# A change to a kernel

A Trainium2 kernel in raw Bass. Each change is traced through the code before it is run; then its result is given, and at the end why.

## The inputs

From the reference program:

~~~python
kernel_name = 'mk_vit_tower_cls_d1_tok_img768_r4_720362'
~~~

The reference program's inputs, by name, type and shape:

~~~text
x: float32 [16, 3, 96, 96]
cls_tok: float32 [1, 1, 192]
L0_tok_W_emb: float32 [768, 192]
L0_tok_b_emb: float32 [192]
L0_tok_pos_embedding: float32 [1, 37, 192]
L0_tok_cls_token: float32 [1, 1, 192]
L0_attn_qkv_w: float32 [576, 192]
L0_attn_out_w: float32 [192, 192]
L0_attn_anchor_q: float32 [1, 12, 192]
L0_attn_w_local: float32 []
L0_attn_w_stride: float32 []
L0_attn_w_global: float32 []
L0_ffn_Wg: float32 [192, 8]
L0_ffn_W1: float32 [8, 192, 768]
L0_ffn_b1: float32 [8, 768]
L0_ffn_W2: float32 [8, 768, 192]
L0_ffn_b2: float32 [8, 192]
~~~

## The kernel

This version passes the check below. Parts that the changes do not touch are left out, as marked.

~~~python
from contextlib import ExitStack
import numpy as np
import concourse.bass as bass
from concourse import mybir
F32 = mybir.dt.float32
F32R = mybir.dt.float32r
I32 = mybir.dt.int32
U32 = mybir.dt.uint32
ALU = mybir.AluOpType
ACT = mybir.ActivationFunctionType
AX = mybir.AxisListType
IMAGES = 16
CH, SIDE, PATCH = 3, 96, 16
GRID = SIDE // PATCH
D = 192
SEQ = GRID * GRID + 2
TOK = IMAGES * SEQ
PER = 3
GTOK = PER * SEQ
GROUPS = -(-IMAGES // PER)
HALF = D // 2
HEADS, HD = 12, 16
HH = HEADS // 2
ANCH = 12
HA = HH * ANCH
WIN, STRIDE = 12, 3
KS = 4
KCH = CH * PATCH * PATCH // 128
E, DF = 8, 768
FCH = DF // 128
TOP = 2
SLOTS = 128
REGION = -(-TOK // SLOTS)
EXTRA = (TOP * TOK - 1) // SLOTS
TILES = E + EXTRA
EMPTY = E * REGION
ROW = D + 2
PASS = DF // 2
AHEAD = 4
WARM = 10
HEAD = 128
TAIL = D - HEAD
BIAS_LO = 96
END = BIAS_LO + 1
NS = 6
EPS_LN = 1e-5
EPS_DEN = 1e-6
ROWS = IMAGES * GRID
def group(g):
    n = min(PER, IMAGES - PER * g)
    return g * GTOK, n * SEQ, n
CONSTS = {
    "ident": (128, 128),
    "band": (GTOK + 1, GTOK),
    "blk": (HALF, HALF),
    "ablk": (HA, HALF),
    "vmask": (GTOK, 2 * PER),
    "strided": (GTOK, GTOK),
    "tri": (GTOK, E * E),
    "before": (GTOK, GTOK),
    "region": (GTOK, E),
    "number": (128, GROUPS + 1),
    "repeat": (SEQ, GTOK),
    "expert": (1, E),
    "full": (1, E * (REGION - 1)),
    "tile": (1, EXTRA * E),
}
OFF = {}
_at = 0
for _n, (_p, _c) in CONSTS.items():
    OFF[_n] = _at
    _at += _c
CONST_COLS = _at
def constants():
    c = np.zeros((128, CONST_COLS), np.float32)
    def put(name, a):
        p, n = CONSTS[name]
        c[:p, OFF[name]:OFF[name] + n] = a.reshape(p, n)
    put("ident", np.eye(128))
    j, s = np.arange(GTOK)[:, None], np.arange(GTOK)[None, :]
    same = j // SEQ == s // SEQ
    band = same & (j >= s - WIN // 2) & (j < s + WIN - WIN // 2)
    pos = np.arange(GTOK) % SEQ
    padded = np.maximum(0, WIN // 2 - pos) + np.maximum(0, pos + (WIN - WIN // 2) - SEQ)
    put("band", np.concatenate([band, padded[None]], 0))
    h = np.arange(HALF) // HD
    put("blk", h[:, None] == h[None, :])
    put("ablk", (np.arange(HA) // ANCH)[:, None] == h[None, :])
    img = (np.arange(GTOK) // SEQ)[:, None] == np.arange(PER)[None, :]
    strided = img & ((np.arange(GTOK) % SEQ % STRIDE) == 0)[:, None]
    put("vmask", np.stack([strided, img], 1))
    put("strided", same & ((np.arange(GTOK) % SEQ % STRIDE) == 0)[:, None])
    e = np.arange(E)
    put("tri", np.broadcast_to((e[:, None] > e[None, :])[None], (GTOK, E, E)))
    put("before", j < s)
    put("region", np.broadcast_to(e * REGION * SLOTS, (GTOK, E)))
    put("number", np.concatenate([np.arange(128)[:, None] + np.arange(GROUPS) * GTOK,
                                  np.arange(128)[:, None] + TOK], 1))
    put("repeat", np.arange(SEQ)[:, None] == (np.arange(GTOK) % SEQ)[None, :])
    put("expert", e)
    put("full", np.broadcast_to(np.arange(1, REGION) * SLOTS, (E, REGION - 1)))
    put("tile", np.broadcast_to(np.arange(EXTRA)[:, None], (EXTRA, E)))
    return c
def build(nc, x, cls_tok, w_emb, b_emb, pos_emb, cls0, qkv_w, out_w, anchor_q, w_loc, w_str, w_glo,
          wg, w1, b1, w2, b2, consts, out):
    sent = nc.dram_tensor("sent", (EMPTY + 1, SLOTS, ROW), F32).ap()
    sums = nc.dram_tensor("sums", (TOK + SLOTS, D), F32).ap()
    halves = nc.dram_tensor("halves", (2, E, DF), F32).ap()
    with ExitStack() as ctx:
        def pool(stack):
            def sb(name, shape, dt=F32):
                return stack.enter_context(nc.sbuf_tensor(name, shape, dt))
            return sb
        def sem(name):
            return ctx.enter_context(nc.semaphore(name))
        ps = [ctx.enter_context(nc.psum_tensor(f"ps{i}", [128, 512], F32)) for i in range(8)]
        sb = pool(ctx)
        cst = sb("cst", [128, CONST_COLS])
        h = sb("h", [GTOK, GROUPS, D])
        stats = sb("stats", [GTOK, GROUPS, 6])
        mv = sb("mv", [GTOK, GROUPS, 2])
        rstd = sb("rstd", [GTOK, GROUPS])
        epsv = sb("epsv", [GTOK, 1])
        ones = sb("ones", [GTOK, 128])
        lead = sb("lead", [1, 1])
        row = sb("row", [GTOK, GROUPS, TOP, ROW])
        blank = sb("blank", [SLOTS, ROW])
        wgs = sb("wgs", [HALF, 2, E])
        b2s = sb("b2s", [E, D])
        x2T = sb("x2T", [HALF, 2, 2, GTOK])
        own = sb("own", [1, E], I32)
        woT = sb("woT", [HALF, 2, D])
        oT = sb("oT", [HALF, 2, 2, GTOK])
        comb = sb("comb", [GTOK, GROUPS, E])
        pair = sb("pair", [GTOK, GROUPS, TOP, E])
        rank = sb("rank", [GTOK, E])
        cmpa = sb("cmpa", [GTOK, E, E])
        cmpb = sb("cmpb", [GTOK, E, E])
        sel = sb("sel", [GTOK, GROUPS, TOP, E])
        both = sb("both", [GTOK, GROUPS, E])
# ... lines 141 to 163 left out
        XW = PER * (GTOK + SEQ)
# ... lines 165 to 217 left out
        def const(name):
            p, n = CONSTS[name]
            return cst[:p, OFF[name]:OFF[name] + n]
# ... lines 221 to 227 left out
        before = const("before")
# ... lines 229 to 252 left out
        pe_weights_turned = sem("pe_weights_turned")
# ... lines 254 to 318 left out
        ac_weights = sem("ac_weights")
# ... lines 320 to 322 left out
        ac_v = sem("ac_v")
        ac_keys_turned = sem("ac_keys_turned")
        ac_local_queries = sem("ac_local_queries")
        ac_strided_queries = sem("ac_strided_queries")
# ... lines 327 to 349 left out
        def patches_of(wh, k):
            return xT[:, k, :].rearrange("p (b s) -> p b s", s=SEQ)[:, :, 2:SEQ].rearrange(
                "p b (i w) -> p w i b", w=GRID)[:, 3 * wh:3 * wh + 3]
        def patch_rows(c, wh):
            return xr[:, 3 * wh:3 * wh + 3, c * PATCH:(c + 1) * PATCH, :]
        def image_rows(c, wh):
            return ximg[:, c, :, 3 * PATCH * wh:3 * PATCH * (wh + 1)].rearrange("p y (w x) -> p w y x", x=PATCH)
        def load_rows(engine, c, i):
            engine.dma_start(ximg[i * IMAGES:(i + 1) * IMAGES, c].rearrange("p y w -> p (y w)"),
                             x.rearrange("b c (i y) w -> c i b (y w)", y=PATCH)[c, i]).then_inc(x_in[c], 16)
        def turned(u):
            return ps[u % 4][:, 0:3 * ROWS].rearrange("p (w i b) -> p w i b", w=3, b=IMAGES)
        def own_columns(g, kind, imgs):
            return qx[:, g % 2, kind].rearrange("p i (b x) -> p i b x", x=GTOK + SEQ)[:, :, 0:imgs, 0:SEQ]
        def xhat_bank(g):
            return ps[7] if g >= 4 else ps[g % 2]
        def by_image(bank, n, imgs):
            return bank.rearrange("p (i t) -> p i t", i=2)[:, :, 0:n].rearrange("p i (b s) -> p i b s", s=SEQ)
        w1lo = w1s[:].bitcast(F32R)
        def patches_over(engine):
            engine.wait_ge(pe_patch_turned, 2 * KCH)
        def turning_over(engine):
            engine.wait_ge(pe_weights_turned, 6)
            engine.wait_ge(pe_base, 1)
        def embedding_over(engine):
            engine.wait_ge(pe_embedded, GROUPS)
        def attention_over(engine):
            engine.wait_ge(pe_heads, GROUPS)
        @block.sync
        def _(sp):
            for c in range(CH):
                if c == CH - 1:
                    sp.dma_start(wemb[:], w_emb.rearrange("(k p) c -> p k c", p=128)).then_inc(wemb_in, 16)
                for i in range(GRID):
                    if i % 3 < 2:
                        load_rows(sp, c, i)
            sp.dma_start(cst[:, 128:], consts[:, 128:]).then_inc(consts_in, 16)
            sp.wait_ge(dv_posb_zero, 1)
            sp.dma_start(posa[0:1, :], cls_tok.rearrange("a b d -> (a b) d")).then_inc(pos_in, 16)
            sp.dma_start(posa[1:SEQ, :], pos_emb[0]).then_inc(pos_in, 16)
            sp.dma_start(posb[1:2, :], cls0.rearrange("a b d -> (a b) d")).then_inc(pos_in, 16)
            sp.dma_start(posb[2:SEQ, :], b_emb.partition_broadcast(SEQ - 2)).then_inc(pos_in, 16)
            sp.dma_start(qkvw[:], qkv_w.rearrange("(r p) c -> p r c", p=HALF)).then_inc(qkvw_in, 16)
            sp.dma_start(outw[:], out_w.rearrange("(r p) c -> p r c", p=HALF)).then_inc(outw_in, 16)
            sp.dma_start(wgs[:], wg.rearrange("(i p) e -> p i e", p=HALF)).then_inc(wg_in, 16)
            sp.dma_start(b2s[:], b2).then_inc(wg_in, 16)
            sp.wait_ge(x_in[CH - 1], 16 * GRID)
            sp.wait_ge(wemb_in, 16)
            sp.dma_start(b1s[:], b1).then_inc(b1_in, 16)
            sp.dma_start(w1s[TAIL:END, :, 1, :], b1.partition_broadcast(END - TAIL)).then_inc(b1_in, 16)
            for e in range(0, E, 2):
                sp.dma_start(w1s[:, e:e + 2, 0], w1[e:e + 2, 0:HEAD].rearrange("e p f -> p e f")).then_inc(w1_in, 16)
                sp.dma_start(w1s[0:TAIL, e:e + 2, 1], w1[e:e + 2, HEAD:D].rearrange("e p f -> p e f")).then_inc(w1_in, 16)
            sp.wait_ge(gp_blank, 1)
            sp.dma_start(sent.rearrange("r p c -> p r c"),
                         blank[:].unsqueeze(1).broadcast_to([SLOTS, EMPTY + 1, ROW])).then_inc(sent_blank, 16)
            sp.dma_start(sums[TOK:], blank[:, 0:D]).then_inc(sums_in, 16)
            def load_w2(e):
                sp.dma_start(w2s[:, e], w2[e].rearrange("(k p) c -> p k c", p=128)).then_inc(w2_in, 16)
            for e in range(AHEAD):
                load_w2(e)
            sp.wait_ge(gp_bias_split, 2)
            sp.wait_ge(b1_in, 32)
            sp.dma_start(halves[0], b1hi[:].bitcast(F32)).then_inc(bias_out, 16)
            sp.dma_start(halves[1], b1lo[:].bitcast(F32)).then_inc(bias_out, 16)
            sp.wait_ge(bias_out, 32)
            sp.dma_start(w1s[TAIL:TAIL + 1, :, 1, :], halves[0:1]).then_inc(bias_in, 16)
            sp.dma_start(w1s[BIAS_LO:END, :, 1, :], halves[1:2]).then_inc(bias_in, 16)
            attention_over(sp)
            for e in range(AHEAD, E):
                load_w2(e)
            def repeat_high(e):
                sp.wait_ge(ac_w1_high, e + 1)
                sp.dma_start(w1hi[TAIL:128, e, 1, :].bitcast(F32), w1hi[0:TAIL, e, 1, :].bitcast(F32)).then_inc(dup_in, 16)
            for e in range(E - 2):
                repeat_high(e)
            sp.wait_ge(sent_in, 16 * TOP * GROUPS)
            def load_tile(j):
                if j < E:
                    source = sent[j * REGION]
                else:
                    place_of = sp.value_load(tab[0:1, 1, j - E:j - E + 1], min_val=0, max_val=EMPTY)
                    source = sent[bass.ds(place_of, 1)].rearrange("r p c -> (r p) c")
                sp.dma_start(xs[:, j % NS, 0:D], source[:, 0:D]).then_inc(xs_in[j % NS], 16)
                sp.dma_start(xs[:, j % NS, D:], source[:, HEAD:]).then_inc(xs_in[j % NS], 16)
            for j in range(NS):
                load_tile(j)
            for g in range(GROUPS):
                t0, n, _ = group(g)
                sp.wait_ge(dv_first, g + 1)
                sp.dma_start(sums[t0:t0 + n, :], first[0:n, g, :]).then_inc(sums_in, 16)
            for e in range(E - 2, E):
                repeat_high(e)
            sp.wait_ge(dv_tab, 1)
            for j in range(NS, TILES):
                sp.wait_ge(pe_tile_turned, j - NS + 1)
                sp.wait_ge(added, 16 * (j - NS + 1))
                load_tile(j)
            sp.wait_ge(added, 16 * TILES)
            flat = out.rearrange("b s d -> (b s) d")
            sp.dma_start(flat.rearrange("(q r) c -> q (r c)", q=IMAGES),
                         sums[0:TOK].rearrange("(q r) c -> q (r c)", q=IMAGES)).then_inc(out_done, 16)
            sp.wait_ge(out_done, 16)
        @block.tensor
        def _(pe):
            pe.wait_ge(dv_one, 1)
            for n in range(WARM):
                pe.matmul(ps[4][:, 0:128], ones[:], ones[:], start=True, stop=True)
            pe.wait_ge(ident_in, 16)
            def turn_patches(k):
                for wh in range(2):
                    u = 2 * k + wh
                    if wh:
                        pe.wait_ge(ac_patch_rows, k // 2 + 1)
                    else:
                        pe.wait_ge(dv_patch_rows, k // 2 + 1)
                    if u >= 4:
                        pe.wait_ge(ac_patches if wh else dv_patches, k - 1)
                    for w in range(3):
                        last = pe.transpose(ps[u % 4][:, w * ROWS:(w + 1) * ROWS],
                                            xr[:, 3 * wh + w, 8 * k:8 * k + 8, :].rearrange("p y x -> p (y x)"),
                                            ident[0:ROWS, 0:ROWS])
                    last.then_inc(pe_patch_turned, 1)
            def embed_part(g, k):
                t0, n, _ = group(g)
                ins = pe.matmul(ps[6 + g % 2][0:n, 0:D], xT[:, k, t0:t0 + n], wemb[:, k, :],
                                start=(k == 0), stop=(k == KCH - 1))
                if k == KCH - 1:
                    ins.then_inc(pe_embedded, 1)
            def first_parts(k):
                if k == 0:
                    pe.wait_ge(wemb_in, 16)
                    pe.wait_ge(dv_class_zero, 1)
                pe.wait_ge(dv_patches, k + 1)
                pe.wait_ge(ac_patches, k + 1)
                for g in range(2):
                    embed_part(g, k)
            for k in range(KCH):
                turn_patches(k)
                if k >= 2:
                    first_parts(k - 2)
            first_parts(KCH - 2)
            first_parts(KCH - 1)
            pe.wait_ge(consts_in, 16)
            pe.wait_ge(pos_in, 64)
            for k, part in enumerate((posa, posb)):
                last = pe.matmul(ps[5][0:GTOK, 0:D], const("repeat"), part[:], start=(k == 0), stop=(k == 1))
            last.then_inc(pe_base, 1)
            def turn_projections():
                pe.wait_ge(qkvw_in, 16)
                pe.wait_ge(ac_base, 1)
                for i in range(2):
                    for r3 in range(2):
                        for r in range(3):
                            last = pe.transpose(ps[2 + 2 * i + r3][0:HALF, r * HALF:(r + 1) * HALF],
                                                qkvw[:, 3 * r3 + r, i * HALF:(i + 1) * HALF], ident[0:HALF, 0:HALF])
                        last.then_inc(pe_weights_turned, 1)
            def turn_anchors():
                pe.wait_ge(outw_in, 16)
                pe.wait_ge(ac_weights, 3)
                for i in range(2):
                    for r in range(2):
                        last = pe.transpose(ps[4][0:HALF, (2 * i + r) * HALF:(2 * i + r + 1) * HALF],
                                            outw[:, r, i * HALF:(i + 1) * HALF], ident[0:HALF, 0:HALF])
                last.then_inc(pe_weights_turned, 1)
                pe.wait_ge(gp_anchors, 2)
                pe.wait_ge(ac_weights, 4)
                for i in range(2):
                    anchors = aqT[:, i].rearrange("p h d -> p (h d)")
                    pe.transpose(ps[5][0:HALF, i * HA:(i + 1) * HA], anchors, ident[0:HA, 0:HA])
                    last = pe.matmul(ps[5][0:GTOK, 160 + i * HALF:160 + (i + 1) * HALF], ones[0:HA, 0:GTOK], anchors,
                                     start=True, stop=True)
                last.then_inc(pe_weights_turned, 1)
            def embed(g):
                pe.wait_ge(dv_embedded, g - 1)
                for k in range(KCH):
                    embed_part(g, k)
            def xhat_turn(g):
                t0, n, _ = group(g)
                pe.wait_ge(dv_xhat, g + 1)
                if g >= 4:
                    pe.wait_ge(dv_embedded, GROUPS)
                    pe.wait_ge(ac_xhat_turned, g)
                elif g >= 2:
                    pe.wait_ge(ac_xhat_turned, g - 1)
                for i in range(2):
                    last = pe.transpose(xhat_bank(g)[0:HALF, i * GTOK:i * GTOK + n],
                                        xn[0:n, g, i * HALF:(i + 1) * HALF], ident[0:n, 0:n])
                last.then_inc(pe_xhat_turned, 1)
            turn_projections()
            xhat_turn(0)
            def project_qkv(g):
                t0, n, _ = group(g)
                if g == 0:
                    pe.wait_ge(ac_weights, 4)
                pe.wait_ge(ac_xhat_turned, g + 1)
                if g >= 2:
                    pe.wait_ge(ac_strided_queries, g - 1)
                elif g == 1:
                    pe.wait_ge(dv_features, 1)
                if g >= 1:
                    pe.wait_ge(ac_keys_turned, g)
                for i in range(2):
                    last = pe.matmul(ps[2][0:n, 0:2 * D], xhT[:, i, t0:t0 + n], wT[:, i, 0:2 * D],
                                     start=(i == 0), stop=(i == 1))
                last.then_inc(pe_qk, 1)
                for i in range(2):
                    last = pe.matmul(ps[3][0:n, 0:D], xhT[:, i, t0:t0 + n], wT[:, i, 2 * D:3 * D],
                                     start=(i == 0), stop=(i == 1))
                last.then_inc(pe_v, 1)
            def project_out(g):
                t0, n, _ = group(g)
                pe.wait_ge(ac_heads, g + 1)
                pe.wait_ge(ac_from_anchors, min(g + 2, GROUPS))
                for i in range(2):
                    last = pe.matmul(ps[0][0:n, 0:D], oT[:, g % 2, i, 0:n], woT[:, i, :], start=(i == 0), stop=(i == 1))
                last.then_inc(pe_projected, 1)
            def outputs(g, i):
                t0, n, imgs = group(g)
                w = max(n, HALF)
                pe.wait_ge(dv_keys_values, 4 * g + 4)
                pe.wait_ge(dv_windows, 4 * g + 4)
                pe.wait_ge(gp_head_values, HH * (g + 1))
                pe.wait_ge(ac_from_anchors, g + 1)
                if g >= 1:
                    pe.wait_ge(ac_heads, g)
                else:
                    pe.wait_ge(ac_xhat_turned, GROUPS)
                o = ps[7][0:HALF, i * GTOK:i * GTOK + w]
                for hh in range(HH):
                    pe.matmul(o, vexp[0:n, g % 2, i * HH + hh, :], at[0:n, g % 2, i * HH + hh, 0:w],
                              start=(hh == 0), stop=False, skip_group_check=True)
                for kind in range(2):
                    for b in range(imgs):
                        last = pe.matmul(o, kvb[:, g % 2, i, kind * PER + b, :],
                                         qx[:, g % 2, kind, i, b * GTOK:b * GTOK + w],
                                         start=False, stop=(kind == 1 and b == imgs - 1), skip_group_check=True)
                if i == 1:
                    last.then_inc(pe_heads, 1)
            def key_sums(g):
                t0, n, _ = group(g)
                pe.wait_ge(dv_features, g + 1)
                if g >= 1:
                    pe.wait_ge(dv_key_sums, g)
                else:
                    pe.wait_ge(ac_weights, 6)
                pe.matmul(ps[4][0:n, 0:D], band[:, 0:n], ktok[:, g % KS, :], start=True, stop=True)
                pe.matmul(ps[4][0:n, D:2 * D], strided[0:n, 0:n], ktok[0:n, g % KS, :], start=True, stop=True).then_inc(pe_key_sums, 1)
            def turn_keys(g):
                t0, n, _ = group(g)
                pe.wait_ge(ac_v, g + 1)
                for i in range(2):
                    last = pe.transpose(ps[3][0:HALF, i * GTOK:i * GTOK + n], ktok[0:n, g % KS, i * HALF:(i + 1) * HALF],
                                        ident[0:n, 0:n])
                last.then_inc(pe_keys_turned, 1)
            def turn_queries(g):
                t0, n, imgs = group(g)
                pe.wait_ge(dv_queries, g + 1)
                pe.wait_ge(dv_features, min(g + 2, GROUPS))
                for kind in range(2):
                    for i in range(2):
                        c = (2 * kind + i) * GTOK
                        last = pe.transpose(ps[2][0:HALF, c:c + n], qsc[0:n, g % 2, kind, i * HALF:(i + 1) * HALF],
                                            ident[0:n, 0:n])
                last.then_inc(pe_queries_turned, 1)
                if g == 0:
                    pe.wait_ge(ac_xhat_turned, 4)
                if g >= 4:
                    pe.wait_ge(dv_logits, g - 3)
                for i in range(2):
                    last = pe.transpose(ps[1][0:HALF, i * GTOK:i * GTOK + n], qsc[0:n, g % 2, 2, i * HALF:(i + 1) * HALF],
                                        ident[0:n, 0:n])
                last.then_inc(pe_queries_turned, 1)
            def through_anchors(g):
                t0, n, imgs = group(g)
                pe.wait_ge(ac_global_queries, g + 1)
                pe.wait_ge(dv_image_sums, g + 1)
                if g == 0:
                    pe.wait_ge(ac_xhat_turned, 3)
                if g >= 1:
                    pe.wait_ge(ac_from_anchors, g)
                if g >= 2:
                    pe.wait_ge(dv_h2, g - 1)
                for i in range(2):
                    pe.matmul(ps[0][0:HA, i * GTOK:i * GTOK + n], aq[:, i, :], qgT[:, g % 2, i, 0:n],
                              start=True, stop=True)
                for i in range(2):
                    last = pe.matmul(ps[0][0:HA, 256 + i * PER:256 + i * PER + imgs], aq[:, i, :], ksum[:, g, i, 0:imgs],
                                     start=True, stop=True)
                last.then_inc(pe_on_anchors, 1)
            def keys_values(g, m):
                t0, n, imgs = group(g)
                i, kind = m // 2, m % 2
                pe.wait_ge(gp_masked_values, 2 * g + i + 1)
                if 4 * g + m >= 1:
                    pe.wait_ge(dv_keys_values, 4 * g + m)
                pe.matmul(ps[5][0:HALF, 0:imgs * HALF], ktok[0:n, g % KS, i * HALF:(i + 1) * HALF],
                          vm[0:n, g % 2, i, kind * PER:kind * PER + imgs, :],
                          start=True, stop=True).then_inc(pe_keys_values, 1)
            def scores(g, m):
                t0, n, _ = group(g)
                i = m // 2
                pe.wait_ge(ac_keys_turned, g + 1)
                pe.wait_ge(ac_local_queries, g + 1)
                if 4 * g + m >= 1:
                    pe.wait_ge(dv_windows, 4 * g + m)
                else:
                    pe.wait_ge(dv_embedded, GROUPS)
                pe.matmul(ps[6][0:n, 0:3 * n], kT[:, g % 3, i, 0:n],
                          qlb[:, g % 2, i, 3 * (m % 2):3 * (m % 2) + 3, 0:n],
                          start=True, stop=True).then_inc(pe_scores, 1)
            def from_anchors(g):
                t0, n, _ = group(g)
                pe.wait_ge(dv_anchored, 2 * (g + 1))
                for i in range(2):
                    last = pe.matmul(ps[0][0:HALF, i * GTOK:i * GTOK + n], aqT[:, i].rearrange("p h d -> p (h d)"),
                                     qas[:, g % 2, i, 0:n], start=True, stop=True)
                last.then_inc(pe_from_anchors, 1)
            def x2_turn(g):
                t0, n, _ = group(g)
                pe.wait_ge(dv_x2, g + 1)
                pe.wait_ge(ac_global_queries, min(g + 4, GROUPS))
                if g >= 1:
                    pe.wait_ge(dv_logits, g)
                for i in range(2):
                    last = pe.transpose(ps[1][0:HALF, i * GTOK:i * GTOK + n],
                                        row[0:n, g, 0, i * HALF:(i + 1) * HALF], ident[0:n, 0:n])
                last.then_inc(pe_x2_turned, 1)
            def logits(g):
                t0, n, _ = group(g)
                pe.wait_ge(ac_x2_turned, g + 1)
                for i in range(2):
                    last = pe.matmul(ps[1][0:n, 256:256 + E], x2T[:, g % 2, i, 0:n], wgs[:, i, :],
                                     start=(i == 0), stop=(i == 1))
                last.then_inc(pe_logits, 1)
            def places(g):
                t0, n, _ = group(g)
                pe.wait_ge(dv_both, 2 * g + 2)
                pe.wait_ge(dv_key_sums, GROUPS)
                if g >= 1:
                    pe.wait_ge(dv_places, g)
                pe.matmul(ps[4][0:n, 0:E], before[0:n, 0:n], both[0:n, g, :], start=True, stop=False)
                pe.matmul(ps[4][0:n, 0:E], ones[:, 0:n], run[:, g, :], start=False, stop=True).then_inc(pe_places, 1)
            def turn_combine(gs):
                pe.wait_ge(dv_combine, gs[-1] + 1)
                if gs[0] == 0:
                    pe.wait_ge(dv_keys_values, 4 * GROUPS)
                else:
                    pe.wait_ge(ac_combine_turned, 1)
                for g in gs:
                    n = group(g)[1]
                    last = pe.transpose(ps[5][0:E, (g - gs[0]) * GTOK:(g - gs[0]) * GTOK + n], comb[0:n, g, :], ident[0:n, 0:n])
                last.then_inc(pe_combine_turned, 1)
            def output_biases(gs):
                pe.wait_ge(ac_combine_turned, 1 if gs[0] == 0 else 2)
                if gs[0] == 0:
                    pe.wait_ge(dv_windows, 4 * GROUPS)
                    pe.wait_ge(ac_heads, GROUPS)
                else:
                    pe.wait_ge(dv_places, GROUPS)
                for g in gs:
                    t0, n, _ = group(g)
                    pe.matmul(ps[(6, 7, 4)[g // 2]][0:n, (g % 2) * 256:(g % 2) * 256 + D], cT[:, t0:t0 + n], b2s[:],
                              start=True, stop=True).then_inc(pe_out_bias, 1)
            for t in range(GROUPS + 5):
                if t == 3:
                    pe.wait_ge(wg_in, 32)
                if 0 <= t - 3 < GROUPS:
                    through_anchors(t - 3)
                for m in range(4):
                    if 0 <= t - 3 < GROUPS:
                        keys_values(t - 3, m)
                        scores(t - 3, m)
                    if m == 0 and 0 <= t - 1 < GROUPS:
                        key_sums(t - 1)
                        turn_keys(t - 1)
                    if m == 0 and 1 <= t < 4:
                        xhat_turn(t + 1)
                    if m == 1 and 0 <= t - 2 < GROUPS:
                        turn_queries(t - 2)
                    if m == 1 and t == 3:
                        xhat_turn(5)
                    if m < 2 and 0 <= t - 4 < GROUPS:
                        outputs(t - 4, m)
                    if m == 0 and t == GROUPS + 3:
                        x2_turn(GROUPS - 2)
                        places(GROUPS - 3)
                    if m == 2:
                        if 0 <= t - 3 < GROUPS:
                            from_anchors(t - 3)
                        if t - 5 == GROUPS - 1 or 0 <= t - 5 < GROUPS - 2:
                            x2_turn(t - 5)
                if 0 <= t - 5 < GROUPS:
                    logits(t - 5)
                if t - 5 == GROUPS - 1:
                    places(GROUPS - 2)
                    output_biases(range(4))
                if 0 <= t - 6 < GROUPS - 3:
                    places(t - 6)
                if 0 <= t - 4 < GROUPS:
                    project_out(t - 4)
                if t == GROUPS + 3:
                    turn_combine(range(4))
                if 1 <= t < GROUPS - 3:
                    embed(t + 3)
                if t < GROUPS:
                    project_qkv(t)
                if t == 0:
                    turn_anchors()
                    xhat_turn(1)
                    embed(2)
                    embed(3)
            places(GROUPS - 1)
            pe.matmul(ps[0][0:1, 0:E], ones[:, 0:1], run[:, GROUPS, :], start=True, stop=True).then_inc(pe_counts, 1)
            turn_combine(range(4, GROUPS))
            output_biases(range(4, GROUPS))
            def turn_tokens(j):
                pe.wait_ge(xs_in[j % NS], 32 * (j // NS + 1))
                if j >= 2:
                    pe.wait_ge(dv_x_low, j - 1)
                pe.transpose(ps[j % 2][:, 0:SLOTS], xs[:, j % NS, 0:HEAD], ident)
                pe.transpose(ps[j % 2][:, SLOTS:2 * SLOTS],
                             xs[:, j % NS, HEAD:D + TAIL],
                             ident).then_inc(pe_tile_turned, 1)
            def of_expert(weights, expert):
                return weights[:, bass.ds(expert, 1)].rearrange("p e f -> p (e f)")
            def hidden(j, expert):
                pe.wait_ge(ac_x_high, j + 1)
                pe.wait_ge(dv_x_low, j + 1)
                for c in range(2):
                    if j >= 1:
                        pe.wait_ge(dv_hidden if c else ac_hidden, j)
                    cols = slice(c * PASS, (c + 1) * PASS)
                    products = ((xhi[:, j % 2, 0, :], w1hi[:, :, 0, cols]),
                                (xlo[:, j % 2, :], w1hi[:, :, 0, cols]),
                                (xhi[:, j % 2, 0, :], w1lo[:, :, 0, cols]),
                                (xhi[:, j % 2, 1, :], w1hi[:, :, 1, cols]),
                                (xend[:, j % 2, :], w1lo[0:END, :, 1, cols]))
                    for n, (xx, ww) in enumerate(products):
                        last = pe.matmul(ps[2 + c][:, 0:PASS], xx, of_expert(ww, expert),
                                         start=(n == 0), stop=(n == len(products) - 1))
                    last.then_inc(pe_hidden, 1)
            def turn_hidden(j):
                if j >= 1:
                    pe.wait_ge(ac_hidden_turned, j)
                    pe.wait_ge(dv_hidden_turned, j)
                for c in range(2):
                    pe.wait_ge(dv_hidden if c else ac_hidden, j + 1)
                    for k in range(3):
                        last = pe.transpose(ps[4 + c][:, k * 128:(k + 1) * 128],
                                            hid[:, (3 * c + k) * 128:(3 * c + k + 1) * 128], ident)
                    last.then_inc(pe_hidden_turned, 1)
            def answers(j, expert):
                if j >= 2:
                    pe.wait_ge(ac_answers, j - 1)
                pe.wait_ge(ac_hidden_turned, j + 1)
                pe.wait_ge(dv_hidden_turned, j + 1)
                for k in range(FCH):
                    last = pe.matmul(ps[6 + j % 2][:, 0:D], hidT[:, k, :],
                                     of_expert(w2s[:, :, k, :], expert),
                                     start=(k == 0), stop=(k == FCH - 1))
                last.then_inc(pe_answers, 1)
            pe.wait_ge(dv_count, 1)
            turn_tokens(0)
            turn_tokens(1)
            pe.wait_ge(gp_own, 1)
            pe.wait_ge(bias_in, 32)
            experts = {}
            for j in range(TILES + 1):
                if j < E:
                    pe.wait_ge(ac_w1_high, j + 1)
                    pe.wait_ge(dv_w1_low, j + 1)
                    pe.wait_ge(dup_in, 16 * (j + 1))
                    experts[j] = pe.value_load(own[0:1, j:j + 1], min_val=0, max_val=E - 1)
                elif j < TILES:
                    if j == E:
                        pe.wait_ge(dv_tab, 1)
                    experts[j] = pe.value_load(tab[0:1, 0, j - E:j - E + 1], min_val=0, max_val=E - 1)
                if j < TILES:
                    hidden(j, experts[j])
                if j == 1:
                    pe.wait_ge(w2_in, 16 * E)
                if j >= 1:
                    answers(j - 1, experts[j - 1])
                if j + 2 < TILES:
                    turn_tokens(j + 2)
                if j == 0:
                    pe.wait_ge(dv_first, GROUPS)
                if j < TILES:
                    turn_hidden(j)
        @block.vector
        def _(ve):
            links = [0]
            def link(ins):
                links[0] += 1
                ins.then_inc(dv, 1)
                ve.wait_ge(dv, links[0])
            ve.memset(ones[:], 1.0).then_inc(dv_one, 1)
            ve.memset(posb[0:1, :], 0.0).then_inc(dv_posb_zero, 1)
            ve.memset(xT[:].rearrange("p k (b s) -> p k b s", s=SEQ)[:, :, :, 0:2], 0.0).then_inc(dv_class_zero, 1)
            ve.memset(epsv[:], EPS_LN).then_inc(dv_eps, 1)
            ve.memset(qx[:], 0.0).then_inc(dv_qx_zero, 1)
            ve.wait_ge(dv_class_zero, 1)
            for c in range(CH):
                ve.wait_ge(x_in[c], 16 * GRID)
                ve.tensor_copy(patch_rows(c, 0), image_rows(c, 0)).then_inc(dv_patch_rows, 1)
                for k in (2 * c, 2 * c + 1):
                    ve.wait_ge(pe_patch_turned, 2 * k + 1)
                    ve.tensor_copy(patches_of(0, k), turned(2 * k)).then_inc(dv_patches, 1)
            def blend():
                ve.wait_ge(wv_in, 48)
                link(ve.tensor_reduce(wv[:, 3:4], wv[:, 0:3], AX.X, ALU.max))
                ve.tensor_scalar(wvn[:, 0:3], wv[:, 0:3], wv[:, 3:4], None, ALU.subtract).then_inc(dv_band_diff, 1)
                ve.wait_ge(ac_band_exp, 1)
                link(ve.tensor_reduce(wv[:, 3:4], wv[:, 0:3], AX.X, ALU.add))
                link(ve.reciprocal(wvn[:, 3:4], wv[:, 3:4]))
                link(ve.tensor_scalar(wvn[:, 0:3], wv[:, 0:3], wvn[:, 3:4], None, ALU.mult))
                ve.wait_ge(anc_in, 32)
                ve.tensor_scalar(anc[1][:], anc[0][:], 0.0, None, ALU.min).then_inc(dv_anchors, 1)
                ve.wait_ge(ac_anchor_exp, 1)
                ve.scalar_tensor_tensor(anc[3][:], anc[0][:], 0.0, anc[2][:], ALU.max, ALU.add).then_inc(dv_anchors, 1)
            blend()
            def moments(g, n, src):
                link(ve.bn_stats(stats[0:n, g, :], src))
                ve.bn_aggr(mv[0:n, g, :], stats[0:n, g, :]).then_inc(dv_moments, 1)
            def normalise(g, n, src, dst, layer):
                ve.wait_ge(ac_root, GROUPS * layer + g + 1)
                link(ve.reciprocal(rstd[0:n, g:g + 1], rstd[0:n, g:g + 1]))
                return ve.tensor_scalar(dst, src, mv[0:n, g, 0:1], rstd[0:n, g:g + 1],
                                        ALU.subtract, ALU.mult)
            ve.wait_ge(ac_base, 1)
            def embedded(g):
                n = group(g)[1]
                ve.wait_ge(pe_embedded, g + 1)
                ve.tensor_tensor(h[0:n, g, :], ps[6 + g % 2][0:n, 0:D], hbase[0:n, :], ALU.add).then_inc(dv_embedded, 1)
                ve.wait_ge(dv_embedded, g + 1)
                moments(g, n, h[0:n, g, :])
            def xhat(g):
                n = group(g)[1]
                normalise(g, n, h[0:n, g, :], xn[0:n, g, :], 0).then_inc(dv_xhat, 1)
# ... lines 890 to 926 left out
            def image_key_sums(g):
                t0, n, imgs = group(g)
                ve.wait_ge(ac_keys_turned, g + 1)
                ve.tensor_reduce(ksum[:, g, :, 0:imgs], kT[:, g % 3, :, 0:n].rearrange("p i (b s) -> p i b s", s=SEQ),
                                 AX.X, ALU.add).then_inc(dv_image_sums, 1)
# ... lines 932 to 944 left out
            def own_blocks(g, m):
                t0, n, imgs = group(g)
                if g >= 2:
                    ve.wait_ge(pe_heads, g - 1)
                ve.wait_ge(pe_keys_values, 4 * g + m + 1)
                i, kind = m // 2, m % 2
                ve.tensor_tensor(kvb[:, g % 2, i, kind * PER:kind * PER + imgs, :],
                                 ps[5][0:HALF, 0:imgs * HALF].rearrange("p (b c) -> p b c", c=HALF),
                                 blk.unsqueeze(1).broadcast_to([HALF, imgs, HALF]), ALU.mult).then_inc(dv_keys_values, 1)
            def windows(g, m):
                t0, n, _ = group(g)
                ve.wait_ge(pe_scores, 4 * g + m + 1)
                ve.tensor_tensor(at[0:n, g % 2, 3 * m:3 * m + 3, 0:n],
                                 ps[6][0:n, 0:3 * n].rearrange("p (a s) -> p a s", a=3),
                                 band[0:n, 0:n].unsqueeze(1).broadcast_to([n, 3, n]), ALU.mult).then_inc(dv_windows, 1)
            def residual(g):
                t0, n, _ = group(g)
                ve.wait_ge(pe_projected, g + 1)
                ve.tensor_tensor(h[0:n, g, :], ps[0][0:n, 0:D], h[0:n, g, :], ALU.add).then_inc(dv_h2, 1)
                ve.wait_ge(dv_h2, g + 1)
                moments(g, n, h[0:n, g, :])
            def tokens_out(g):
                n = group(g)[1]
                normalise(g, n, h[0:n, g, :], row[0:n, g, 0, 0:D], 1).then_inc(dv_x2, 1)
            def take_logits(g):
                n = group(g)[1]
                ve.wait_ge(pe_logits, g + 1)
                ve.tensor_copy(pair[0:n, g, 0, :], ps[1][0:n, 256:256 + E]).then_inc(dv_logits, 1)
            def take_places(g):
                n = group(g)[1]
                ve.wait_ge(pe_places, g + 1)
                ve.tensor_tensor(pair[0:n, g, 1, :], ps[4][0:n, 0:E], const("region")[0:n, :], ALU.add).then_inc(dv_places, 1)
# ... lines 977 to 1018 left out
            for t in range(GROUPS + 5):
# ... lines 1020 to 1024 left out
                for m in range(4):
# ... lines 1026 to 1028 left out
                    if m == 0:
# ... lines 1030 to 1033 left out
                        if 0 <= t - 5 < GROUPS - 2:
                            tokens_out(t - 5)
                    if m == (1 if t == 3 else 0) and 0 <= t - 1 < GROUPS:
                        scaled_queries(t - 1)
                        image_key_sums(t - 1)
                    if m == 1 and 0 <= t - 6 < GROUPS - 3:
                        route(t - 6)
                    if m == 1 and 0 <= t - 7 < GROUPS - 4:
                        send(t - 7)
                if t == GROUPS + 3:
# ... lines 1044 to 1075 left out
            attention_over(ve)
            link(ve.tensor_scalar(xend[TAIL:BIAS_LO], ones[TAIL:BIAS_LO, 0:2].unsqueeze(2).broadcast_to([BIAS_LO - TAIL, 2, SLOTS]),
                                  0.0, None, ALU.mult))
            for r in (TAIL, BIAS_LO):
                link(ve.tensor_copy(xend[r:r + 1], ones[r:r + 1, 0:2].unsqueeze(2).broadcast_to([1, 2, SLOTS])))
            def weights_low(e):
                ve.wait_ge(ac_w1_high, e + 1)
                ve.tensor_tensor(w1lo[:, e, 0], w1s[:, e, 0], w1hi[:, e, 0].bitcast(F32), ALU.subtract)
                ve.tensor_tensor(w1lo[0:TAIL, e, 1], w1s[0:TAIL, e, 1], w1hi[0:TAIL, e, 1].bitcast(F32),
                                 ALU.subtract).then_inc(dv_w1_low, 1)
# ... lines 1086 to 1089 left out
            weights_low(1)
            count, start, end, rest = (tiles[:, k, :] for k in range(4))
            link(ve.tensor_tensor(full[:], counts[:].unsqueeze(2).broadcast_to([1, E, REGION - 1]),
                                  const("full").rearrange("p (e r) -> p e r", e=E), ALU.is_gt))
            link(ve.tensor_reduce(count, full[:], AX.X, ALU.add))
            link(ve.tensor_tensor(ge[:, 0, 0:E, :], count.unsqueeze(1).broadcast_to([1, E, E]),
                                  tri[0:1].rearrange("p (a b) -> p a b", a=E), ALU.mult))
            link(ve.tensor_reduce(start, ge[:, 0, 0:E, :], AX.X, ALU.add))
            link(ve.tensor_tensor(end, start, count, ALU.add))
            link(ve.tensor_scalar(rest, count, -1.0, float(REGION), ALU.mult, ALU.add))
            number = const("tile").rearrange("p (j e) -> p j e", e=E)
            link(ve.tensor_tensor(ge[:, 0], number, end.unsqueeze(1).broadcast_to([1, EXTRA, E]), ALU.is_ge))
# ... lines 1102 to 1107 left out
            def tokens_low(j):
                ve.wait_ge(ac_x_high, j + 1)
                if j >= 2:
                    ve.wait_ge(pe_hidden, 2 * (j - 1))
                ve.tensor_tensor(xlo[:, j % 2, :], ps[j % 2][:, 0:SLOTS], xhi[:, j % 2, 0].bitcast(F32), ALU.subtract)
                ve.tensor_tensor(xhi[TAIL:128, j % 2, 1, :], ps[j % 2][TAIL:128, SLOTS:2 * SLOTS],
                                 xhi[TAIL:128, j % 2, 1].bitcast(F32), ALU.subtract).then_inc(dv_x_low, 1)
# ... lines 1115 to 1135 left out
        def _(ac):
# ... lines 1137 to 1141 left out
            ac.wait_ge(dv_one, 1)
            ac.activation(lead[:], ones[0:1, 0:1], ACT.Exp)
            ac.wait_ge(dv_class_zero, 1)
            for c in range(CH):
# ... lines 1146 to 1157 left out
            def root(g, layer):
                t0, n, _ = group(g)
                ac.wait_ge(dv_moments, GROUPS * layer + g + 1)
                ac.activation(rstd[0:n, g:g + 1], mv[0:n, g, 1:2], ACT.Sqrt, bias=epsv[0:n, :]).then_inc(ac_root, 1)
            def xhat_out(g):
                t0, n, _ = group(g)
                ac.wait_ge(pe_xhat_turned, g + 1)
                ac.activation(xhT[:, :, t0:t0 + n],
                              xhat_bank(g)[0:HALF, 0:2 * GTOK].rearrange("p (i t) -> p i t", i=2)[:, :, 0:n],
                              ACT.Copy).then_inc(ac_xhat_turned, 1)
# ... lines 1168 to 1174 left out
            def anchors_out():
                ac.wait_ge(pe_weights_turned, 5)
                ac.activation(woT[:].rearrange("p i c -> p (i c)"), ps[4][0:HALF, 0:2 * D], ACT.Copy).then_inc(ac_weights, 1)
                ac.wait_ge(pe_weights_turned, 6)
                ac.activation(aqs[:], ps[5][0:GTOK, 160:160 + D], ACT.Copy).then_inc(ac_anchor_sum, 1)
                ac.activation(aq[:].rearrange("p i c -> p (i c)"), ps[5][0:HALF, 0:2 * HA], ACT.Copy).then_inc(ac_weights, 1)
            def heads_out(g):
                t0, n, _ = group(g)
                ac.wait_ge(pe_heads, g + 1)
                if g >= 2:
                    ac.wait_ge(pe_projected, g - 1)
                ac.activation(oT[:, g % 2, :, 0:n],
                              ps[7][0:HALF, 0:2 * GTOK].rearrange("p (i t) -> p i t", i=2)[:, :, 0:n], ACT.Copy).then_inc(ac_heads, 1)
# ... lines 1188 to 1204 left out
            def weight(g):
                t0, n, _ = group(g)
                ac.wait_ge(dv_diff, g + 1)
                ac.activation(diff[0:n, g, 1:2], diff[0:n, g, 0:1], ACT.Exp).then_inc(ac_weight_exp, 1)
            def x2_out(g):
                t0, n, _ = group(g)
                ac.wait_ge(pe_x2_turned, g + 1)
                if g >= 2:
                    ac.wait_ge(pe_logits, g - 1)
                ac.activation(x2T[:, g % 2, :, 0:n],
                              ps[1][0:HALF, 0:2 * GTOK].rearrange("p (i t) -> p i t", i=2)[:, :, 0:n],
                              ACT.Copy).then_inc(ac_x2_turned, 1)
            ac.wait_ge(dv_qx_zero, 1)
            patches_over(ac)
            def combine_out(c):
                lo, hi = 4 * c * GTOK, (4 * GTOK, TOK)[c]
                ac.wait_ge(pe_combine_turned, c + 1)
                ac.activation(cT[:, lo:hi], ps[5][0:E, 0:hi - lo], ACT.Copy).then_inc(ac_combine_turned, 1)
            def weights_high(e):
                ac.activation(w1hi[:, e, 0], w1s[:, e, 0], ACT.Copy)
                ac.activation(w1hi[0:TAIL, e, 1], w1s[0:TAIL, e, 1], ACT.Copy).then_inc(ac_w1_high, 1)
            for t in range(GROUPS + 5):
                if 0 <= t - 1 < GROUPS:
# ... lines 1228 to 1231 left out
                    ac.activation(kT[:, (t - 1) % 3, :, 0:n],
                                  ps[3][0:HALF, 0:2 * GTOK].rearrange("p (i t) -> p i t", i=2)[:, :, 0:n], ACT.Copy).then_inc(ac_keys_turned, 1)
                if 1 <= t < 4:
                    xhat_out(t + 1)
# ... lines 1236 to 1288 left out
            def tokens_high(j):
                ac.wait_ge(pe_tile_turned, j + 1)
                if j >= 2:
                    ac.wait_ge(pe_hidden, 2 * (j - 1))
                ac.activation(xhi[:, j % 2], ps[j % 2][:, 0:2 * SLOTS].rearrange("p (i t) -> p i t", i=2), ACT.Copy)
                ac.activation(xend[0:TAIL, j % 2, :], ps[j % 2][0:TAIL, SLOTS:2 * SLOTS], ACT.Copy).then_inc(ac_x_high, 1)
            def weigh(j):
                ac.wait_ge(pe_answers, j + 1)
                if j >= 2:
                    ac.wait_ge(added, 16 * (j - 1))
                ac.activation(ys[:, j % 2, :], ps[6 + j % 2][:, 0:D], ACT.Copy,
                              scale=xs[:, j % NS, D + TAIL:D + TAIL + 1]).then_inc(ac_answers, 1)
# ... lines 1301 to 1326 left out
            def link(ins, signal=gp):
                linked[id(signal)] = linked.get(id(signal), 0) + 1
                ins.then_inc(signal, 1)
                po.wait_ge(signal, linked[id(signal)])
# ... lines 1331 to 1344 left out
            def copy_row(g):
                n = group(g)[1]
                po.wait_ge(dv_x2, g + 1)
                link(po.tensor_copy(row[0:n, g, 1, 0:D], row[0:n, g, 0, 0:D]), gp_row)
            def scatter(g):
                n = group(g)[1]
                po.wait_ge(dv_row, g + 1)
                for k in range(TOP):
                    po.indirect_dma_start(sent.rearrange("r p c -> (r p) c"),
                                          bass.IndirectOffsetOnAxis(ap=index[0:n, g, k:k + 1], axis=0),
                                          row[0:n, g, k, :], None).then_inc(sent_in, 16)
# ... lines 1356 to 1390 left out
_INS = ["x", "cls_tok", "L0_tok_W_emb", "L0_tok_b_emb", "L0_tok_pos_embedding", "L0_tok_cls_token",
        "L0_attn_qkv_w", "L0_attn_out_w", "L0_attn_anchor_q", "L0_attn_w_local", "L0_attn_w_stride",
        "L0_attn_w_global", "L0_ffn_Wg", "L0_ffn_W1", "L0_ffn_b1", "L0_ffn_W2", "L0_ffn_b2"]
def kernel(**inputs):
# ... lines 1395 to 1398 left out
    for name in _INS:
        a = np.ascontiguousarray(inputs[name])
        arrays[f"in_{name}"] = a
        args.append(nc.dram_tensor(f"in_{name}", a.shape, mybir.dt.from_np(a.dtype), kind="ExternalInput").ap())
    arrays["in_constants"] = constants()
    args.append(nc.dram_tensor("in_constants", (128, CONST_COLS), F32, kind="ExternalInput").ap())
    args.append(nc.dram_tensor("out", (IMAGES, SEQ, D), F32, kind="ExternalOutput").ap())
# ... lines 1406 to 1409 left out
~~~

## The check

Each version is built for the chip and then run in the instruction-level simulator with its race detector on. The run must end, and the outputs must be finite and agree with the reference within bounds. A version can fail by a data race, a semaphore race, a deadlock, NaN or inf, wrong values, a read of memory that it has not written, or a refusal by the build. The simulator fills memory that was never written with NaN and refuses most reads of bytes that still belong to an earlier tile.

## Change 1, to the kernel above

~~~diff
--- before.py
+++ after.py
@@ -37,7 +37,7 @@
 ROW = D + 2
 PASS = DF // 2
 AHEAD = 4
-WARM = 10
+WARM = 30
 HEAD = 128
 TAIL = D - HEAD
 BIAS_LO = 96
@@ -452,9 +452,11 @@
             sp.wait_ge(out_done, 16)
         @block.tensor
         def _(pe):
+            def hold_clock(bank, count):
+                for _ in range(count):
+                    pe.matmul(bank[:, 0:128], ones[:], ones[:], start=True, stop=True)
             pe.wait_ge(dv_one, 1)
-            for n in range(WARM):
-                pe.matmul(ps[4][:, 0:128], ones[:], ones[:], start=True, stop=True)
+            hold_clock(ps[4], WARM)
             pe.wait_ge(ident_in, 16)
             def turn_patches(k):
                 for wh in range(2):
@@ -486,8 +488,12 @@
                     embed_part(g, k)
             for k in range(KCH):
                 turn_patches(k)
+                if k == 1:
+                    hold_clock(ps[4], 10)
                 if k >= 2:
                     first_parts(k - 2)
+                if k == 3:
+                    hold_clock(ps[4], 4)
             first_parts(KCH - 2)
             first_parts(KCH - 1)
             pe.wait_ge(consts_in, 16)
@@ -537,7 +543,9 @@
                                         xn[0:n, g, i * HALF:(i + 1) * HALF], ident[0:n, 0:n])
                 last.then_inc(pe_xhat_turned, 1)
             turn_projections()
+            hold_clock(ps[1], 7)
             xhat_turn(0)
+            hold_clock(ps[1], 2)
             def project_qkv(g):
                 t0, n, _ = group(g)
                 if g == 0:
@@ -717,9 +725,15 @@
                 if 0 <= t - 3 < GROUPS:
                     through_anchors(t - 3)
                 for m in range(4):
+                    if t == GROUPS + 2:
+                        if m == 0:
+                            pe.wait_ge(ac_keys_turned, GROUPS)
+                        hold_clock(ps[3], 2)
                     if 0 <= t - 3 < GROUPS:
                         keys_values(t - 3, m)
                         scores(t - 3, m)
+                    if m == 0 and t == 2:
+                        hold_clock(ps[5], 4)
                     if m == 0 and 0 <= t - 1 < GROUPS:
                         key_sums(t - 1)
                         turn_keys(t - 1)
@@ -729,11 +743,16 @@
                         turn_queries(t - 2)
                     if m == 1 and t == 3:
                         xhat_turn(5)
+                    if m == 0 and t == GROUPS + 3:
+                        hold_clock(ps[3], 2)
                     if m < 2 and 0 <= t - 4 < GROUPS:
                         outputs(t - 4, m)
                     if m == 0 and t == GROUPS + 3:
                         x2_turn(GROUPS - 2)
+                        hold_clock(ps[3], 2)
                         places(GROUPS - 3)
+                    if m == 2 and t == GROUPS + 4:
+                        hold_clock(ps[3], 7)
                     if m == 2:
                         if 0 <= t - 3 < GROUPS:
                             from_anchors(t - 3)
@@ -742,6 +761,7 @@
                 if 0 <= t - 5 < GROUPS:
                     logits(t - 5)
                 if t - 5 == GROUPS - 1:
+                    hold_clock(ps[3], 3)
                     places(GROUPS - 2)
                     output_biases(range(4))
                 if 0 <= t - 6 < GROUPS - 3:
@@ -759,10 +779,13 @@
                     xhat_turn(1)
                     embed(2)
                     embed(3)
+            hold_clock(ps[3], 6)
             places(GROUPS - 1)
             pe.matmul(ps[0][0:1, 0:E], ones[:, 0:1], run[:, GROUPS, :], start=True, stop=True).then_inc(pe_counts, 1)
+            hold_clock(ps[3], 8)
             turn_combine(range(4, GROUPS))
             output_biases(range(4, GROUPS))
+            hold_clock(ps[3], 22)
             def turn_tokens(j):
                 pe.wait_ge(xs_in[j % NS], 32 * (j // NS + 1))
                 if j >= 2:
~~~

### Trace

1. The hunks, in order.
- `WARM` goes from 10 to 30.
- A helper `hold_clock(bank, count)` issues `pe.matmul(bank[:, 0:128], ones[:], ones[:], start=True, stop=True)`; the warm loop calls it on ps[4].
- In the patch loop: 10 matmuls into ps[4] at k=1 and 4 at k=3.
- After `turn_projections()`: 7 into ps[1]; after `xhat_turn(0)`: 2 into ps[1].
- At t=GROUPS+2: a wait `pe.wait_ge(ac_keys_turned, GROUPS)` at m=0, and 2 into ps[3] for each m.
- At t=2, m=0: 4 into ps[5].
- At t=GROUPS+3, m=0: 2 into ps[3] before `outputs` and 2 after `x2_turn`.
- At t=GROUPS+4: 7 into ps[3] at m=2 and 3 before `places(GROUPS - 2)`.
- After the loop: 6, 8 and 22 into ps[3]. No semaphore is incremented anywhere.

2. The constants: SEQ=6*6+2=38, GTOK=3*38=114, GROUPS=ceil(16/3)=6, KCH=3*256/128=6.

3. Operand legality. `ones` is [114,128] F32, so lhsT gives K=114 and 128 output rows, and rhs gives 128 columns. The output is [128,128] F32 in a [128,512] bank: 512 bytes of a 2 KiB bank. `ones` is written by `ve.memset(ones[:], 1.0).then_inc(dv_one, 1)`, and `pe.wait_ge(dv_one, 1)` stands before the first call. Every result is 114.0, which is finite.

4. Do the start flags spoil an open accumulation? The Trainium skill (PSUM) states that a matmul with `first_mm` clears the written bits of its whole bank over the quadrants written. So each call must not share a bank with an open group. At k=3 the embedding groups of ps[6] and ps[7] are open across k, while the calls use ps[4]. `outputs` keeps one group per half in ps[7], and no call falls inside the function. `places` opens and closes ps[4] within itself. No call lands in an open group's bank.

5. ps[4] at k=1 and k=3. `turned(u)` uses ps[u % 4], that is 0 to 3. The embedding uses 6 and 7, the base ps[5]. The first other writer of ps[4] is `turn_projections` at i=1, r3=0, bank 2+2+0=4, later on the same engine. No reader of ps[4] precedes it, so the calls meet only TensorE writes, which land in issue order.

6. ps[1] after `turn_projections()`. Is a patch still being copied out of it? Patches in ps[1] are u=1, 5, 9, so k=0, 2, 4 with wh=1, read by ScalarE under `ac_patches`. Before this point `first_parts(5)` executed `pe.wait_ge(ac_patches, k + 1)`, value 6. All six copies are finished. `xhat_turn(0)` uses `ps[g % 2]` = ps[0], so ScalarE's `xhat_out(0)` reads ps[0] while the 2 further calls write ps[1]: different banks. The next true writer of ps[1] is `xhat_turn(1)`, at the end of t=0 on the same queue, and it rewrites what `xhat_out(1)` reads. Closed by `ac_patches` reaching 6.

7. ps[5] at t=2, m=0. The earlier data in ps[5]: the base (read under `ac_base`), projection weights (under the fourth `ac_weights`), and anchors written by `turn_anchors` at t=0. ScalarE reads the anchors twice: `aqs` with `ac_anchor_sum`, then `aq` with `ac_weights`, the sixth increment (four, then woT, then aq). Has TensorE waited for it by t=2? At t=1, `key_sums(0)` takes the else branch `pe.wait_ge(ac_weights, 6)`. That is before t=2.

8. The `aqs` read carries another semaphore, `ac_anchor_sum`; does the sixth `ac_weights` cover it? It is issued before `aq` on the same ScalarE queue. The skill's PSUM page gives ScalarE's queue as strict FIFO, and the sixth increment belongs to the later activation, so the earlier read is over. The printed kernel orders things likewise in `tokens_high`, where only the second activation signals. The next writer of ps[5] is `keys_values(0, 0)` at t=3 with start=True, on the same engine; `own_blocks` reads only after `pe_keys_values`. No needed data is lost: `woT` comes from ps[4], and `aq` and `aqs` were already copied.

9. ps[3] at t=8. Its tenants: V from `project_qkv` (last at t=5), then `turn_keys(5)` at t=6, m=0. `turn_keys` waits `ac_v` at g+1, so V was copied before being overwritten. The keys are read by the ScalarE copy into `kT`, which increments `ac_keys_turned`. The added wait asks for GROUPS=6, the sixth copy, so every key copy is over before the first ps[3] call.

10. Can that wait hang? In t=8, `through_anchors(5)` runs first and waits `pe.wait_ge(dv_image_sums, g + 1)`, value 6. `image_key_sums(5)` itself waits `ac_keys_turned` 6 before incrementing. So TensorE reaches the new line with the value already at 6. `scores(5, 0)` asks for the same value a few lines later. The only printed increment is the kT copy, in ScalarE order, so no second increment can satisfy the wait.

11. ps[3] from t=8 to the end of the attention. `heads_out` reads ps[7], `x2_out` ps[1], `residual` ps[0], `take_places` ps[4], `combine_out` ps[5], `windows` ps[6]. `output_biases` writes ps[6], ps[7], ps[4]. None is bank 3. At t=9 the calls stand before `outputs(5, 0)` and after `x2_turn(4)`; at t=10 before `x2_turn(5)` and before `places(4)`. They carry no wait, and need none after step 9.

12. After the last 22 calls, `turn_tokens` writes ps[0] and ps[1]. `hidden(0)` at c=1 writes `ps[2 + c]` = ps[3] with start at n==0. It clears the bits and overwrites columns 0 to 383, which include the 128 columns filled with 114.0. The 114.0 does not leak into a sum. Both are TensorE writes with full row span, in issue order.

13. Do the calls disturb a neighbour's completion signal? `last.then_inc(...)` remains on the same real instruction in every function; for example `pe_xhat_turned` stays on the transpose. The calls come after those returns and change no count. Reads of `ones` are shared with VectorE's later reads for `xend`, and these two engines' reads of one SBUF tensor do not conflict.

14. Left-out lines: features, scaled_queries, over_anchors, route, send and spread may read PSUM. Bank reuse in the printed PE code bounds them in part: in the attention loop, after `project_qkv(0)`, ps[3] is rewritten after `ac_v` and `ac_keys_turned`, among other waits, and ps[5] by `keys_values`. Their text is not guessed at.

15. Weighing. No fault was met. The riskiest new access is the ps[5] write at t=2 against the two anchor copies, closed by `pe.wait_ge(ac_weights, 6)` in `key_sums(0)`; next is ps[3] at t=8, closed by the added `ac_keys_turned` wait. The forecast is that the version passes.

Verdict before the run: it passes the check (chance of passing: 94 in 100).

### Result

The version passed the check.

## Why change 1 passed

A near version failed with a data race:

~~~text
PsumBankConflict: PSUM bank conflict (core 0): Activation READ(ps4) and the earlier PE WRITE(ps4) both use PSUM bank 4, partitions 0-31, and nothing orders them: the earlier instruction is PE instruction #113 and engine Activation is only synchronized with PE instructions through #103.
Prior Instruction I-502 :  PE Matmult out=[dt.float32@ps4_set:[[512, 128], [1, 128]]] in=[dt.float32@ones_set:[[128, 114], [1, 128]], dt.float32@ones_set:[[128, 114], [1, 128]]] start_tensor_calc=True stop_tensor_calc=True tile_size=(128, 128) tile_position=(0, 0) 
[cut]
~~~

From that version to this one:

~~~diff
--- before.py
+++ after.py
@@ -544,7 +544,7 @@
                 last.then_inc(pe_xhat_turned, 1)
             turn_projections()
-            hold_clock(ps[4], 7)
+            hold_clock(ps[1], 7)
             xhat_turn(0)
-            hold_clock(ps[4], 2)
+            hold_clock(ps[1], 2)
             def project_qkv(g):
                 t0, n, _ = group(g)
~~~

The place where the near version broke is the call right after `turn_projections()`. That function leaves transposed weights in ps[2] to ps[5] (`ps[2 + 2 * i + r3]`), signals each bank with `pe_weights_turned`, and does not wait for ScalarE's copies. A matmul into one of those banks is then a TensorE write that nothing orders against the pending read.

The passing version writes ps[1]. Its last tenants were the patches u=1, 5, 9, and `pe.wait_ge(ac_patches, k + 1)` in `first_parts(5)` has already waited for 6. `xhat_turn(0)` uses ps[0], so the 2 later calls also meet no reader.

The near version used ps[4], the bank of i=1, r3=0. The message names an Activation READ of ps4 against PE #113, a matmul of `ones` by `ones`, with Activation synchronized only through #103. The reader is likely the weight copy, whose text is left out. The count fits: three transposes into ps[5] and seven calls after #103 make #113.

The rule is in the message: two engines on the same bank and partitions need an order. The PSUM page agrees. By the code the calls would also overwrite columns 0 to 127 of the weights with 114.0; the message reports only the race and does not show the values.

The trace in hindsight. The forecast was right. Step 6 decided it: it asked who still reads ps[1] and closed the doubt with `ac_patches` at 6, while step 7 noted that ps[5] needs its copies awaited. Recounted: GROUPS 6, KCH 6, t=8 for the new wait, six key copies, columns 0 to 383 in `hidden`. Step 8 rests on an inference: strict FIFO issue on ScalarE is stated, but completion of the earlier read before the later signal is not. The simulator accepted this order, which settles nothing about the chip. Step 7 leans on left-out ScalarE lines for the first four `ac_weights`, and step 14 on left-out lines of the reading engines for the other readers; the pass settles these doubts for the checker only.

To carry over. When dummy matmuls are added to keep the tensor engine busy, check for each call that the bank's last real result has been copied out under a wait the tensor queue has already made, especially right after a function that fills banks and only signals.
